# A change to a kernel

A Trainium2 kernel in raw Bass. Each change is traced through the code before it is run; then its result is given, and at the end why.

## The inputs

From the reference program:

~~~python
kernel_name = 'mk_seq_preln_d4_jaxref_r8_82fd76'
~~~

The reference program's inputs, by name, type and shape:

~~~text
L0_attn_x: float32 [2, 1024, 256]
L0_attn_Wq: float32 [256, 256]
L0_attn_bq: float32 [256]
L0_attn_Wk: float32 [256, 256]
L0_attn_bk: float32 [256]
L0_attn_Wv: float32 [256, 256]
L0_attn_bv: float32 [256]
L0_attn_Wo: float32 [256, 256]
L0_attn_bo: float32 [256]
L0_ffn_in_gamma: float32 [256]
L0_ffn_in_beta: float32 [256]
L0_ffn_agg_w: float32 [256, 256]
L0_ffn_agg_b: float32 [256]
L0_ffn_pn_gamma: float32 [256]
L0_ffn_pn_beta: float32 [256]
L0_ffn_d1_w: float32 [256, 1024]
L0_ffn_d1_b: float32 [1024]
L0_ffn_d2_w: float32 [1024, 256]
L0_ffn_d2_b: float32 [256]
L0_ffn_bc_w: float32 [256, 256]
L0_ffn_bc_b: float32 [256]
L0_ffn_gate_w: float32 [256, 256]
L0_ffn_gate_b: float32 [256]
L0_ffn_out_gamma: float32 [256]
L0_ffn_out_beta: float32 [256]
L1_attn_Wq: bfloat16 [4, 256, 256]
L1_attn_bq: bfloat16 [4, 256]
L1_attn_Wk: bfloat16 [4, 256, 256]
L1_attn_bk: bfloat16 [4, 256]
L1_attn_Wv: bfloat16 [4, 256, 256]
L1_attn_bv: bfloat16 [4, 256]
L1_attn_Wo: bfloat16 [4, 256, 256]
L1_attn_bo: bfloat16 [4, 256]
L1_ffn_w_norm: float32 [256]
L1_ffn_w_router: float32 [256, 32]
L1_ffn_w_gate: float32 [32, 256, 176]
L1_ffn_w_up: float32 [32, 256, 176]
L1_ffn_w_down: float32 [32, 176, 256]
L1_ffn_sw_gate: float32 [256, 704]
L1_ffn_sw_up: float32 [256, 704]
L1_ffn_sw_down: float32 [704, 256]
L1_ffn_w_shared_gate: float32 [256, 1]
L2_attn_ln_w: float32 [256]
L2_attn_ln_b: float32 [256]
L2_attn_in_proj_w: float32 [1288, 256]
L2_attn_dt_bias: float32 [8]
L2_attn_A_log: float32 [8]
L2_attn_Dp: float32 [8]
L2_attn_norm_w: float32 [512]
L2_attn_out_proj_w: float32 [256, 512]
L2_attn_fc1_w: float32 [1024, 256]
L2_attn_fc1_b: float32 [1024]
L2_attn_fc2_w: float32 [256, 1024]
L2_attn_fc2_b: float32 [256]
L2_ffn_gate_w: float32 [8, 256]
L2_ffn_expert_gate: float32 [8, 176, 256]
L2_ffn_expert_up: float32 [8, 176, 256]
L2_ffn_expert_down: float32 [8, 256, 176]
L2_ffn_shared_gate: float32 [352, 256]
L2_ffn_shared_up: float32 [352, 256]
L2_ffn_shared_down: float32 [256, 352]
L3_attn_w_qkvz: float32 [8192, 256]
L3_attn_w_ba: float32 [64, 256]
L3_attn_conv_w: float32 [6144, 1, 4]
L3_attn_A_log: float32 [32]
L3_attn_dt_bias: float32 [32]
L3_attn_norm_weight: float32 [64]
L3_attn_w_out: float32 [256, 2048]
L3_ffn_w_gate_up: float32 [2048, 256]
L3_ffn_w_proj: float32 [256, 1024]
~~~

## The kernel

This version passes the check below. Parts that the changes do not touch are left out, as marked.

~~~python
import numpy as np
from contextlib import ExitStack
import concourse.bass as bass
from concourse import mybir
FIRST_STAGE, LAST_STAGE = 0, 7
F32 = mybir.dt.float32
BF16 = mybir.dt.bfloat16
I32 = mybir.dt.int32
U32 = mybir.dt.uint32
ALU = mybir.AluOpType
ACT = mybir.ActivationFunctionType
AX = mybir.AxisListType
P = 128
B, S, H = 2, 1024, 256
T = B * S
NT = T // P
KC = H // P
BANK = 512
# ... lines 19 to 21 left out
        sb = lambda name, shape, dt=F32: es.enter_context(nc.sbuf_tensor(name, shape, dt))
# ... lines 23 to 28 left out
        self.ps = es.enter_context(nc.psum_tensor("ps", [P, 8, BANK], F32))
class Phase:
# ... lines 31 to 41 left out
    def sb(self, name, shape, dt=F32):
        return self.es.enter_context(self.nc.sbuf_tensor(f"{self.tag}_{name}", shape, dt))
    def sem(self, name):
        self.sems.append(self.nc.alloc_semaphore(f"{self.tag}_{name}"))
        return self.sems[-1]
    def block(self):
        return self.es.enter_context(self.nc.Block())
def load_and_constants(core):
    nc = core.nc
    with Phase(core, "init") as ph:
        loaded, filled, shaped = ph.sem("loaded"), ph.sem("filled"), ph.sem("shaped")
# ... lines 53 to 67 left out
def layer_norm(core, tag):
    nc = core.nc
    with Phase(core, tag) as ph:
        stats = ph.sb("stats", [P, NT, 6])
        mv = ph.sb("mean_var", [P, NT, 2])
        std = ph.sb("std", [P, NT])
        rstd = ph.sb("rstd", [P, NT])
        stats_ready, mv_ready, std_ready, rstd_ready = (ph.sem(n) for n in ("stats", "mv", "std", "rstd"))
        h_ready, turned, copied = ph.sem("h"), ph.sem("turned"), ph.sem("copied")
        block = ph.block()
        @block.vector
        def _(dve):
# ... lines 80 to 85 left out
            dve.reciprocal(rstd[:], std[:]).then_inc(rstd_ready, 1)
            dve.wait_ge(rstd_ready, 1)
            for t in range(NT):
                dve.tensor_scalar(core.h[:, t, :], core.x[:, t, :], mv[:, t, 0:1], rstd[:, t:t + 1],
                                  ALU.subtract, ALU.mult).then_inc(h_ready, 1)
        @block.scalar
        def _(act):
            act.wait_ge(mv_ready, NT)
            act.activation(std[:], mv[:, :, 1], ACT.Sqrt, bias=core.eps[:, 0:1]).then_inc(std_ready, 1)
            for u in range(NT // 2):
                act.wait_ge(turned, u + 1)
                act.activation(core.hT[:, :, u * 2 * P:(u + 1) * 2 * P],
                               core.ps[:, u % 4, :].rearrange("p (k n) -> p k n", k=KC), ACT.Copy).then_inc(copied, 1)
# ... lines 99 to 115 left out
def attention0(core):
    nc, ps, hT, dram = core.nc, core.ps, core.hT, core.dram
    with Phase(core, "a0") as ph:
# ... lines 119 to 140 left out
        (const, const2, wload0, wload1, wvload, zeroed, idb, proj, rotd, q_ready, k_ready, qb_ready, kz_ready, vproj, v_done, smax, mx_ready, top_ready,
         filled, freed, scores, probs, pv_done, o_copied, y_done, x_added) = (
            ph.sem(n) for n in names)
# ... lines 144 to 219 left out
        def _(pe):
# ... lines 221 to 359 left out
            for t in range(NT):
                if t >= 8:
                    pe.wait_ge(x_added, t - 7)
# ... lines 363 to 366 left out
        def copy_out(act, w, n):
# ... lines 368 to 370 left out
            act.activation(oun[:, w % 2, :], ps[:, OB, :], ACT.Copy).then_inc(o_copied, 1)
        @block.scalar
        def _(act):
            act.wait_ge(const, 16 * 4)
            for n, (f, i, c) in enumerate(pairs):
                tok = slice(i * BANK, (i + 1) * BANK)
                if c == 0:
                    act.wait_ge(q_ready, n // 2 + 1)
                    act.activation(qbf[:, f, tok], q[:, f, tok], ACT.Copy).then_inc(qb_ready, 1)
                else:
                    act.wait_ge(k_ready, n // 2 + 1)
                    for p in range(PA0):
                        act.activation(kzb[:, f, p, tok], rot[:, n % 3, 0, :], ACT.Copy, scale=par[:, p:p + 1])
                    for p in range(PA0):
                        last = act.activation(kz[:, f, p, tok], rot[:, n % 3, 0, :], ACT.Copy, scale=par[:, p:p + 1])
# ... lines 386 to 399 left out
        def _(dve):
# ... lines 401 to 490 left out
            for t in range(NT):
                dve.wait_ge(y_done, t + 1)
                dve.tensor_tensor(core.x[:, t, :], ps[:, t % 8, 0:H], core.x[:, t, :], ALU.add).then_inc(x_added, 1)
# ... lines 494 to 525 left out
class Chain:
    def __init__(self, eng, sem, base=0):
        self.eng, self.sem, self.base, self.n = eng, sem, base, 0
    def link(self, ins):
        self.n += 1
        ins.then_inc(self.sem, 1)
        self.eng.wait_ge(self.sem, self.base + self.n)
# ... lines 533 to 535 left out
def thought0(core):
    nc, ps, hT, dram = core.nc, core.ps, core.hT, core.dram
    with Phase(core, "f0") as ph:
# ... lines 539 to 546 left out
        th, cen, sq, t = (ph.sb(n, [P, KC, B]) for n in ("th", "cen", "sq", "t"))
        mean, std, rstd = (ph.sb(n, [P, B]) for n in ("mean", "std", "rstd"))
# ... lines 549 to 552 left out
        (load, g_done, gated, summed, squared, var_sum, std_ready, t_ready, lin, a_ready, gelu, dlin, rep_ready, bc_done,
         bc_ready, dve_own, pool_own, o_ready, stat, aggr, so_ready, norm, load_first, sig, biased) = (ph.sem(n) for n in (
             "load", "g_done", "gated", "summed", "squared", "var_sum", "std", "t", "lin", "a", "gelu", "dlin", "rep", "bc_done",
# ... lines 556 to 573 left out
        def _(pe):
# ... lines 575 to 582 left out
            def moments(n, v):
# ... lines 584 to 589 left out
                for k in range(KC):
                    last = pe.matmul(VAR, core.ones[:], sq[:, k, :], start=(k == 0), stop=(k == KC - 1))
# ... lines 592 to 626 left out
        def _(act):
            def gate_copy(s, j):
                act.wait_ge(g_done, 4 * s + j + 1)
                act.activation(gate[:, bass.ds(4 * s + j, 1), :].rearrange("p o n -> p (o n)"), ps[:, j, 0:H],
                               ACT.Copy).then_inc(gated, 1)
            act.wait_ge(var_sum, 1)
            act.activation(std[:], VAR, ACT.Sqrt, bias=core.eps[:, 1:2], scale=1.0 / H).then_inc(std_ready, 1)
            with act.Fori(0, STEPS0) as s:
                act.wait_ge(var_sum, s + 2)
                act.activation(std[:], VAR, ACT.Sqrt, bias=core.eps[:, 1:2], scale=1.0 / H).then_inc(std_ready, 1)
# ... lines 637 to 642 left out
            for c in range(4):
                if c == 1:
                    act.wait_ge(bc_done, 1)
                    act.activation(bcast[:], chain.rearrange("p (b n) -> p b n", b=B), ACT.Copy).then_inc(bc_ready, 1)
# ... lines 647 to 653 left out
        def _(dve):
            dve.wait_ge(load_first, 16 * 3)
            def norm_t(own, n, v, g, b):
                dve.wait_ge(summed, n + 1)
                own.link(dve.tensor_scalar(mean[:], SUM, 1.0 / H, None, ALU.mult))
                own.link(dve.tensor_tensor(cen[:], v, over(mean[:]), ALU.subtract))
                dve.tensor_tensor(sq[:], cen[:], cen[:], ALU.mult).then_inc(squared, 1)
                dve.wait_ge(std_ready, n + 1)
                own.link(dve.reciprocal(rstd[:], std[:]))
# ... lines 663 to 704 left out
            def finish(b):
                tiles = range(b * HALF, (b + 1) * HALF)
                dve.wait_ge(aggr, (b + 1) * HALF)
                for n in tiles:
                    dve.scalar_tensor_tensor(out=o[:, n, :], in0=o[:, n, :], scalar=mv[:, n, 0:1], in1=out_g[:], op0=ALU.subtract,
# ... lines 710 to 754 left out
def attention1(core):
    nc, ps, hT, dram = core.nc, core.ps, core.hT, core.dram
    with Phase(core, "a1") as ph:
# ... lines 758 to 765 left out
        nmax, nbias, rs, rinv = (ph.sb(n, [P, 2]) for n in ("nmax", "nbias", "rs", "rinv"))
        (load0, load, w_ready, wqk_done, wqk_ready, wvo_done, wvo_ready, vec_done, vec_ready, q_done, q_ready, v_done, v_ready, s_done,
         own_dve, nb_ready, p_ready, pn_ready, turned, pT_ready, o_done, o_ready, y_done, x_added) = (ph.sem(n) for n in (
             "load0", "load", "w", "wqk_done", "wqk", "wvo_done", "wvo", "vec_done", "vec", "q_done", "q", "v_done", "v", "s_done",
             "own_dve", "nb", "p", "pn", "turned", "pT", "o_done", "o", "y", "x_added"))
# ... lines 771 to 784 left out
        def _(pe):
# ... lines 786 to 867 left out
            for u in range(NT // 2):
                if u >= 4:
                    pe.wait_ge(x_added, u - 3)
# ... lines 871 to 877 left out
        def _(act):
            def product(l):
                act.wait_ge(wqk_done, l + 1)
                act.activation(wqk[:], ps[:, 0, :].rearrange("p (m n) -> p m n", m=KC), ACT.Copy).then_inc(wqk_ready, 1)
# ... lines 882 to 886 left out
            def layer(l, s):
# ... lines 888 to 892 left out
                if l + 1 < LAYERS1:
                    act.activation(w[:], w16[:, l + 1], ACT.Copy).then_inc(w_ready, 1)
                    act.activation(bias[:], b16[:, l + 1], ACT.Copy).then_inc(w_ready, 1)
# ... lines 896 to 908 left out
            act.activation(w[:], w16[:, 0], ACT.Copy).then_inc(w_ready, 1)
            act.activation(bias[:], b16[:, 0], ACT.Copy).then_inc(w_ready, 1)
# ... lines 911 to 915 left out
        def _(dve):
# ... lines 917 to 924 left out
            def layer(l, s):
# ... lines 926 to 940 left out
                for n in range(NT):
# ... lines 942 to 949 left out
                    own.link(dve.reciprocal(rinv[:, n % 2:n % 2 + 1], rs[:, n % 2:n % 2 + 1]))
                    dve.tensor_scalar(prob[:, n % 2, :], prob[:, n % 2, :], rinv[:, n % 2:n % 2 + 1], None,
# ... lines 952 to 961 left out
            for u in range(NT // 2):
                dve.wait_ge(y_done, u + 1)
                xs = core.x[:, 2 * u:2 * u + 2, :]
                dve.tensor_tensor(xs, ps[:, u % 4, :].rearrange("p (t n) -> p t n", t=2), xs, ALU.add).then_inc(x_added, 1)
# ... lines 966 to 974 left out
SC = len(SM)
EG = 4
# ... lines 977 to 990 left out
def shared_rows(pe, core, blocks, sgu, sd, hid, gu, hid_ready, down, x_added):
    ps, hT = core.ps, core.hT
    for b, tb in enumerate(blocks):
        for c in range(SC):
# ... lines 995 to 1001 left out
            last.then_inc(gu, 1)
        pe.wait_ge(hid_ready, (b + 1) * SC)
        for j in range(4):
            if b >= 1 and j % 2 == 0:
                pe.wait_ge(x_added, 4 * b + j - 2)
            for c in range(SC):
                last = pe.matmul(ps[:, 6 + j // 2, (j % 2) * H:(j % 2 + 1) * H], hid[0:SM[c], b, c, j * P:(j + 1) * P],
# ... lines 1009 to 1011 left out
def shared_silu(act, core, silu, gu, hid_ready, silu_ready):
    for n in range(2 * SC):
        c = n % SC
        act.wait_ge(gu, n + 1)
        if n >= 3:
            act.wait_ge(hid_ready, n - 2)
        act.activation(silu[0:SM[c], n % 3, :], core.ps[0:SM[c], 2 * (n % 3), :], ACT.Silu).then_inc(silu_ready, 1)
def route1(core, rows_in, wv, gidx, sgu, sd, sgate, wgu, wd):
    nc, ps, hT, dram, x1 = core.nc, core.ps, core.hT, core.dram, core.h
    with Phase(core, "r1") as ph:
        wn, wr = ph.sb("wn", [P, H]), ph.sb("wr", [P, KC, E1 + 1])
        before, base = ph.sb("before", [P, P]), ph.sb("base", [P, E1])
        four_t, zero = ph.sb("four_t", [P, NT]), ph.sb("zero", [P, 2048])
        ss, std, rstd = ph.sb("ss", [P, NT]), ph.sb("std", [P, NT]), ph.sb("rstd", [P, NT])
# ... lines 1026 to 1036 left out
        silu, hid = ph.sb("silu", [P, 3, BANK]), ph.sb("hid", [P, 2, SC, BANK])
        (load, zeroed, zero_put, consts, x_h, ss_ready, std_ready, x1_ready, turned, hT_ready, logit, ex_in, ex_ready,
         own_dve, mask_ready, counted, routed, scattered, gu, silu_ready, hid_ready, down, x_added, sg_ready, groups) = (
            ph.sem(n) for n in ("load", "zeroed", "zero_put", "consts", "x_h", "ss", "std", "x1", "turned", "hT", "logit", "ex_in",
                                "ex", "own_dve", "mask", "counted", "routed", "scattered", "gu", "silu", "hid", "down",
                                "x_added", "sg", "groups"))
        block = ph.block()
        NTB = T // BANK
# ... lines 1045 to 1084 left out
        def _(act):
            for t in range(NT):
                act.activation(squares[:, t * H:(t + 1) * H], core.h[:, t, :], ACT.Square, accum_out=ss[:, t:t + 1]).then_inc(ss_ready, 1)
            act.wait_ge(ss_ready, NT)
            act.activation(std[:], ss[:], ACT.Sqrt, bias=core.eps[:, 1:2], scale=1.0 / H).then_inc(std_ready, 1)
            for u in range(NT // 2):
                act.wait_ge(turned, u + 1)
                act.activation(hT[:, :, u * 2 * P:(u + 1) * 2 * P], ps[:, u % 4, :].rearrange("p (k n) -> p k n", k=KC),
                               ACT.Copy).then_inc(hT_ready, 1)
# ... lines 1094 to 1098 left out
            shared_silu(act, core, silu, gu, hid_ready, silu_ready)
        @block.tensor
        def _(pe):
# ... lines 1102 to 1123 left out
            shared_rows(pe, core, range(NTB // 2), sgu, sd, hid, gu, hid_ready, down, x_added)
        @block.vector
        def _(dve):
# ... lines 1127 to 1129 left out
            own.link(dve.reciprocal(rstd[:], std[:]))
# ... lines 1131 to 1141 left out
            for b in range(2):
                dve.tensor_tensor(ex[:, b * HALF:(b + 1) * HALF, :], half_logits(b)[:, :, 0:E1],
                                  each(lmax[:, b * HALF:(b + 1) * HALF]), ALU.subtract).then_inc(ex_in, 1)
# ... lines 1145 to 1160 left out
            own.link(dve.tensor_tensor(cnt[:], cnt[:], each(four_t[:]), ALU.subtract))
# ... lines 1162 to 1188 left out
            for tb in range(NTB // 2):
                for c in range(SC):
                    n = tb * SC + c
                    dve.wait_ge(silu_ready, n + 1)
                    dve.tensor_tensor(hid[0:SM[c], tb, c, :], ps[0:SM[c], 2 * (n % 3) + 1, :], silu[0:SM[c], n % 3, :],
                                      ALU.mult).then_inc(hid_ready, 1)
                for j in range(4):
                    t = 4 * tb + j
                    dve.wait_ge(down, t // 2 + 1)
                    dve.scalar_tensor_tensor(out=core.x[:, t, :], in0=ps[:, 6 + j // 2, (j % 2) * H:(j % 2 + 1) * H],
                                             scalar=sgate[:, t:t + 1], in1=core.x[:, t, :], op0=ALU.mult,
                                             op1=ALU.add).then_inc(x_added, 1)
def expert_rows1(core, rows_in, rows_out, wgu, wd):
    nc, ps, dram = core.nc, core.ps, core.dram
    with Phase(core, "e1") as ph:
        xe, xeT = ph.sb("xe", [P, 2, EG, H]), ph.sb("xeT", [P, EG, KC, P])
        silu, hid = ph.sb("silu", [FH1, EG, 2, P]), ph.sb("hid", [FH1, EG, 2, P])
        y = ph.sb("y", [P, 2, EG, H])
        loaded = [ph.sem("loaded0"), ph.sem("loaded1")]
        y_free = [ph.sem("y_free0"), ph.sem("y_free1")]
        turned, xT_ready, gu, silu_ready, hid_ready, down, y_ready = (
            ph.sem(n) for n in ("turned", "xT", "gu", "silu", "hid", "down", "y"))
# ... lines 1211 to 1228 left out
        def _(pe):
            with pe.Fori(0, NG // 2) as i:
                for s in range(2):
# ... lines 1232 to 1239 left out
                    for e in range(EG):
# ... lines 1241 to 1246 left out
                        last.then_inc(gu, 1)
                    for e in range(EG):
# ... lines 1249 to 1251 left out
                        for q in range(2):
                            last = pe.matmul(ps[:, 6 + e // 2, (e % 2) * H:(e % 2 + 1) * H], hid[:, e, q, :], wd[:, s, e, q, :],
# ... lines 1254 to 1256 left out
        def _(act):
# ... lines 1258 to 1260 left out
            with act.Fori(0, NG // 2) as i:
                for s in range(2):
                    n = 2 * i + s
                    for e in range(EG):
                        act.wait_ge(gu, EG * n + e + 1)
                        act.activation(silu[:, e, :, :], ps[0:FH1, 2 + e, 0:2 * P].rearrange("p (q n) -> p q n", q=2),
# ... lines 1267 to 1269 left out
                    act.activation(y[:, s].rearrange("p e n -> p (e n)"), ps[:, 6:8, :].rearrange("p a n -> p (a n)"),
                                   ACT.Copy).then_inc(y_ready, 1)
# ... lines 1272 to 1276 left out
        def _(dve):
            with dve.Fori(0, NG // 2) as i:
                for s in range(2):
# ... lines 1280 to 1283 left out
                    for e in range(EG):
                        dve.wait_ge(silu_ready, EG * n + e + 1)
                        dve.tensor_tensor(hid[:, e, :, :], ps[0:FH1, 2 + e, 2 * P:4 * P].rearrange("p (q n) -> p q n", q=2),
                                          silu[:, e, :, :], ALU.mult).then_inc(hid_ready, 1)
def combine1(core, rows_out, wv, gidx, sgu, sd, sgate):
    nc, ps = core.nc, core.ps
    RING = 8
    with Phase(core, "c1") as ph:
        row = ph.sb("row", [P, RING, H])
        silu, hid = ph.sb("silu", [P, 3, BANK]), ph.sb("hid", [P, 2, SC, BANK])
        fetched = [ph.sem(f"fetched{i}") for i in range(RING)]
        added, gu, silu_ready, hid_ready, down, x_added = (ph.sem(n) for n in ("added", "gu", "silu", "hid", "down", "x_added"))
        block = ph.block()
        NTB = T // BANK
        blocks = range(NTB // 2, NTB)
        @block.gpsimd
        def _(pool):
            for n in range(NT * TOP1):
                t, r = n // TOP1, n % TOP1
                if n >= RING:
                    pool.wait_ge(added, n - RING + 1)
# ... lines 1305 to 1308 left out
        def _(pe):
            shared_rows(pe, core, blocks, sgu, sd, hid, gu, hid_ready, down, x_added)
        @block.scalar
        def _(act):
            shared_silu(act, core, silu, gu, hid_ready, silu_ready)
        @block.vector
        def _(dve):
            def add_rows(t):
                for r in range(TOP1):
                    n = t * TOP1 + r
                    dve.wait_ge(fetched[n % RING], 16 * (n // RING + 1))
                    if r >= 1:
                        dve.wait_ge(added, n)
                    elif t >= NT // 2:
                        dve.wait_ge(x_added, t - NT // 2 + 1)
                    dve.scalar_tensor_tensor(out=core.x[:, t, :], in0=row[:, n % RING, :], scalar=wv[:, r, t:t + 1],
                                             in1=core.x[:, t, :], op0=ALU.mult, op1=ALU.add).then_inc(added, 1)
            for b, tb in enumerate(blocks):
                for c in range(SC):
                    n = b * SC + c
                    dve.wait_ge(silu_ready, n + 1)
                    dve.tensor_tensor(hid[0:SM[c], b, c, :], ps[0:SM[c], 2 * (n % 3) + 1, :], silu[0:SM[c], n % 3, :],
                                      ALU.mult).then_inc(hid_ready, 1)
                    add_rows(n)
                for j in range(4):
                    t = 4 * tb + j
                    dve.wait_ge(down, 2 * b + j // 2 + 1)
                    dve.scalar_tensor_tensor(out=core.x[:, t, :], in0=ps[:, 6 + j // 2, (j % 2) * H:(j % 2 + 1) * H],
                                             scalar=sgate[:, t:t + 1], in1=core.x[:, t, :], op0=ALU.mult,
                                             op1=ALU.add).then_inc(x_added, 1)
# ... lines 1339 to 1360 left out
def affine_norm2(core):
    nc, ps, dram, h = core.nc, core.ps, core.dram, core.h
    with Phase(core, "n2") as ph:
        w, b = ph.sb("w", [P, H]), ph.sb("b", [P, H])
        stats, mv = ph.sb("stats", [P, NT, 6]), ph.sb("mv", [P, NT, 2])
        std, rstd = ph.sb("std", [P, NT]), ph.sb("rstd", [P, NT])
        load, stat, aggr, std_ready, own_dve, x_h, centred, scaled, h_ready, turned, copied = (
            ph.sem(n) for n in ("load", "stat", "aggr", "std", "own_dve", "x_h", "centred", "scaled", "h", "turned", "copied"))
# ... lines 1369 to 1378 left out
        def _(dve):
# ... lines 1380 to 1386 left out
            own.link(dve.reciprocal(rstd[:], std[:]))
            dve.wait_ge(load, 32)
            for t in range(NT + 2):
                if t < NT:
                    dve.wait_ge(x_h, t + 1)
                    dve.tensor_scalar(h[:, t, :], h[:, t, :], mv[:, t, 0:1], rstd[:, t:t + 1], ALU.subtract,
# ... lines 1393 to 1400 left out
        def _(act):
            act.wait_ge(aggr, NT)
            act.activation(std[:], mv[:, :, 1], ACT.Sqrt, bias=core.eps[:, 0:1]).then_inc(std_ready, 1)
            for u in range(NT // 2):
                act.wait_ge(turned, u + 1)
                act.activation(core.hT[:, :, u * 2 * P:(u + 1) * 2 * P],
                               ps[:, u % 4, :].rearrange("p (k n) -> p k n", k=KC), ACT.Copy).then_inc(copied, 1)
# ... lines 1408 to 1418 left out
def scan_mlp2(core):
    nc, ps, hT, dram = core.nc, core.ps, core.hT, core.dram
    with Phase(core, "c2") as ph:
# ... lines 1422 to 1430 left out
        upto, after = ph.sb("upto", [P, P]), ph.sb("after", [P, P])
# ... lines 1432 to 1438 left out
        inter, y, sq = ph.sb("inter", [P, 2, DI2]), ph.sb("y", [P, 2, DI2]), ph.sb("sq", [P, 2, DI2])
        yT = ph.sb("yT", [P, 3, DI2])
        ss, std, rstd = ph.sb("ss", [P, NT]), ph.sb("std", [P, NT]), ph.sb("rstd", [P, NT])
        hid = core.h[:].rearrange("p t n -> p (t n)").rearrange("p (a m n) -> p a m n", a=2, m=MC2)
        (load_tok, load, load_mlp, const, tokp, tok_r, dt_e, dt_r, dA_r, bcp, bc_r, gp, g_r, own_dve, seg_in, segp,
         dec_e, cbp, m_r, x_r, xp_r, intra, interp, upd, inter_r, st_r, y_r, y2_r, ss_r, sd_r, na_r,
         ring_p, evicted, out_p, x_added, biased, op_r) = (ph.sem(n) for n in (
             "load_tok", "load", "load_mlp", "const", "tokp", "tok", "dt_e", "dt", "dA", "bcp", "bc", "gp", "g", "own_dve", "seg_in", "segp",
             "dec_e", "cbp", "m", "x", "xp", "intra", "interp", "upd", "inter", "st", "y", "y2", "ss", "sd", "na",
             "ring", "evicted", "out_p", "x_added", "biased", "op"))
# ... lines 1449 to 1515 left out
        def _(pe):
# ... lines 1517 to 1603 left out
            def outputs(i):
                if i >= 2:
                    pe.wait_ge(x_added, i - 1)
# ... lines 1607 to 1611 left out
                if 0 <= i - 1 < NT:
                    n = i - 1
                    pe.wait_ge(evicted, slot["up", n // 2, 3] + 1)
                    for m in range(MC2):
                        last = pe.matmul(ps[:, OUT, 0:H], hid[:, n // 2 % 2, m, n % 2 * P:(n % 2 + 1) * P], f2[:, m, :],
                                         start=(m == 0), stop=(m == MC2 - 1))
                last.then_inc(out_p, 1)
# ... lines 1619 to 1664 left out
        def _(act):
            def turned_copy(n):
# ... lines 1667 to 1669 left out
                if c == 0:
                    for g in range(KV2):
                        last = act.activation(bT[64 * g:64 * g + 64, g, cols], ps[64 * g:64 * g + 64, 4 + n % 4, :], ACT.Copy)
                else:
                    last = act.activation(cT[:, c - 1, cols], ps[:, 4 + n % 4, :], ACT.Copy)
# ... lines 1675 to 1684 left out
            def up_gelu(j, q):
                act.wait_ge(ring_p, slot["up", j, q] + 1)
                if j >= 2:
                    act.wait_ge(out_p, 2 * j - 2)
                for i in range(2):
                    m = 2 * q + i
                    last = act.activation(hid[:, j % 2, m, :], ps[:, bank("up", j, q), i * B * P:(i + 1) * B * P], ACT.Gelu_apprx_tanh,
# ... lines 1692 to 1698 left out
            def turn_copy(n):
                act.wait_ge(ring_p, slot["turn", n] + 1)
                if n >= 3:
                    act.wait_ge(out_p, n - 1)
                act.activation(yT[:, n % 3, :], ps[:, bank("turn", n), :], ACT.Copy).then_inc(evicted, 1)
            def square(n):
# ... lines 1705 to 1707 left out
                act.activation(sq[:, n % 2, :], y[:, n % 2, :], ACT.Square, accum_out=ss[:, n:n + 1]).then_inc(ss_r, 1)
            def root(n):
                act.wait_ge(ss_r, n + 1)
                act.activation(std[:, n:n + 1], ss[:, n:n + 1], ACT.Sqrt, bias=core.eps[:, 0:1], scale=1.0 / DI2).then_inc(sd_r, 1)
            for t in range(NT):
                act.wait_ge(tokp, t + 1)
                act.activation(tok[:, t, :], ps[:, t % 4, 0:2 * P], ACT.Copy).then_inc(tok_r, 1)
# ... lines 1715 to 1750 left out
        def _(dve):
# ... lines 1752 to 1763 left out
            def residuals(i):
                dve.wait_ge(out_p, i)
# ... lines 1766 to 1769 left out
                if 0 <= i - 2 < NT:
                    n, t = i - 2, order[i - 2]
                    dve.wait_ge(sd_r, n + 1)
                    own.link(dve.reciprocal(rstd[:, n:n + 1], std[:, n:n + 1]))
                    last = dve.scalar_tensor_tensor(out=core.x[:, t, :], in0=ps[:, OUT, H:2 * H], scalar=rstd[:, n:n + 1],
                                                    in1=core.x[:, t, :], op0=ALU.mult, op1=ALU.add)
                last.then_inc(x_added, 1)
# ... lines 1777 to 1864 left out
def experts2(core):
    nc, ps, hT, dram = core.nc, core.ps, core.hT, core.dram
    NTB = T // BANK
    with Phase(core, "e2") as ph:
# ... lines 1869 to 1875 left out
        rest, part = ph.sb("rest", [P, NT, E2]), ph.sb("part", [P, NT, E2], BF16)
        wT = ph.sb("wT", [P, T], BF16)
        silu, hid = ph.sb("silu", [P, 2, BANK]), ph.sb("hid", [P, 2, RC2, BANK])
        (load_r, load, const, logit, ex_in, ex_r, own_dve, w_r, turned, wT_r, gu, silu_r, wsp, hid_r, down, x_added) = (
            ph.sem(n) for n in ("load_r", "load", "const", "logit", "ex_in", "ex", "own_dve", "w", "turned", "wT", "gu", "silu", "wsp",
                                "hid", "down", "x"))
# ... lines 1882 to 1897 left out
        def _(pe):
# ... lines 1899 to 1904 left out
            def gate_up(n):
# ... lines 1906 to 1911 left out
                last.then_inc(gu, 1)
# ... lines 1913 to 1924 left out
            for tb in range(NTB + 1):
                if tb < NTB:
                    tok = slice(tb * BANK, (tb + 1) * BANK)
                    for c in range(RC2):
                        n, m = tb * RC2 + c, RM2[c]
                        if n >= 2:
                            pe.wait_ge(hid_r, n - 1)
# ... lines 1932 to 1934 left out
                if tb >= 1:
                    pe.wait_ge(hid_r, tb * RC2)
                    for j in range(4):
                        t = 4 * (tb - 1) + j
                        if t >= 2:
                            pe.wait_ge(x_added, t - 1)
                        for c in range(RC2):
                            last = pe.matmul(ps[:, 6 + t % 2, 0:H], hid[0:RM2[c], (tb - 1) % 2, c, j * P:(j + 1) * P],
# ... lines 1943 to 1945 left out
        def _(act):
            act.wait_ge(ex_in, 1)
            act.activation(ex[:], ex[:], ACT.Exp).then_inc(ex_r, 1)
            def gate_silu(n):
                m = RM2[n % RC2]
                act.wait_ge(gu, n + 1)
                if n >= 2:
                    act.wait_ge(hid_r, n - 1)
                act.activation(silu[0:m, n % 2, :], ps[0:m, 3 * (n % 2), :], ACT.Silu).then_inc(silu_r, 1)
            gate_silu(0)
            gate_silu(1)
            for q in range(4):
                act.wait_ge(turned, q + 1)
                act.activation(wT[:, q * BANK:(q + 1) * BANK], ps[:, 6 + q % 2, :], ACT.Copy).then_inc(wT_r, 1)
            for n in range(2, NTB * RC2):
                gate_silu(n)
        @block.vector
        def _(dve):
# ... lines 1964 to 1968 left out
            dve.tensor_tensor(ex[:], lg, each(lmax[:]), ALU.subtract).then_inc(ex_in, 1)
# ... lines 1970 to 1985 left out
            own.link(dve.tensor_tensor(rest[:], ex[:], each(linv[:]), ALU.mult))
            for n in range(PARTS2):
                own.link(dve.tensor_copy(part[:], rest[:]))
                last = dve.tensor_copy(w[:, :, n * W2 + 1:(n + 1) * W2], part[:])
                if n < PARTS2 - 1:
                    own.link(dve.tensor_tensor(rest[:], rest[:], part[:], ALU.subtract))
            last.then_inc(w_r, 1)
            for tb in range(NTB + 1):
                for c in range(RC2):
                    if tb < NTB:
                        n, m = tb * RC2 + c, RM2[c]
                        dve.wait_ge(silu_r, n + 1)
                        if tb >= 2:
                            dve.wait_ge(down, 4 * (tb - 1))
                        d = hid[0:m, tb % 2, c, :]
                        own.link(dve.tensor_tensor(d, ps[0:m, 3 * (n % 2) + 1, :], silu[0:m, n % 2, :], ALU.mult))
                        dve.wait_ge(wsp, n + 1)
                        dve.tensor_tensor(d, ps[0:m, 3 * (n % 2) + 2, :], d, ALU.mult).then_inc(hid_r, 1)
                if tb >= 1:
                    for j in range(4):
                        t = 4 * (tb - 1) + j
                        dve.wait_ge(down, t + 1)
                        dve.tensor_tensor(core.x[:, t, :], ps[:, 6 + t % 2, 0:H], core.x[:, t, :], ALU.add).then_inc(x_added, 1)
# ... lines 2009 to 2047 left out
def gates3(core, ct, beta, gl, eg, egr, gcs):
    nc, ps, hT, dram = core.nc, core.ps, core.hT, core.dram
    with Phase(core, "b3") as ph:
        wba, dtb, na = ph.sb("wba", [P, KC, 4 * PAIRS3]), ph.sb("dtb", [4 * PAIRS3, 1]), ph.sb("na", [P, PAIRS3])
        z = ph.sb("z", [4 * PAIRS3, T])
        load, zp, zd, bap, beta_r, va_r, own, mag_r, ln_r, na_r, gl_r, sums, e_r = (
            ph.sem(n) for n in ("load", "zp", "zd", "bap", "beta", "va", "own", "mag", "ln", "na", "gl", "sums", "e"))
# ... lines 2055 to 2097 left out
        def _(act):
# ... lines 2099 to 2115 left out
            act.activation(flat(eg), flat(eg), ACT.Copy, scale=-1.0).then_inc(e_r, 1)
            act.wait_ge(e_r, 6)
        @block.vector
        def _(dve):
# ... lines 2120 to 2131 left out
            dve.tensor_tensor(flat(egr), flat(eg), flat(gl), ALU.subtract).then_inc(mag_r, 1)
# ... lines 2133 to 2138 left out
def heads3(core, ct, beta, gl, eg, egr, gcs):
    nc, ps, hT, dram = core.nc, core.ps, core.hT, core.dram
    with Phase(core, "h3") as ph:
# ... lines 2142 to 2154 left out
        nT, sq = compact("nT"), compact("sq")
# ... lines 2156 to 2158 left out
        rs = sq
        sqo = sq[:].rearrange("p c n -> p (c n)")
# ... lines 2161 to 2170 left out
        (load, wkload, wqload, wvload, wzload, woload, const, proj, ev, pz, zv, cv_d, gm_d, trk, trv, ksq_d, own, sse_d,
         sqv_r, bep_d, k_ev, v_ev, seg, dec_d, db_d, eg_p, egx, qe_d, qsq_d, kk, nt_d, at_d,
         nc_d, nc3_d, xt_d, nq_d, nd_d, sub, xm_d, xd_d, nx, y_d, y4_d, xy, x_d, tt, xtx, uw_p, w_d, u_d, wk, mt_d, pt_d,
         s_p, s_d, loc, o_p, o_d, sqo_d, sqa, ms_p, lnd, rs_d, rz, on_d, y_p, xa) = (ph.sem(n) for n in names)
# ... lines 2175 to 2251 left out
        def _(pool):
# ... lines 2253 to 2269 left out
            def solve(f):
# ... lines 2271 to 2276 left out
                for k in range(DB3 - 1):
# ... lines 2278 to 2283 left out
                    c.link(pool.tensor_tensor(target, target, part, ALU.subtract))
# ... lines 2285 to 2344 left out
        def _(pe):
            pe.wait_ge(const, 3)
            def hold(sem, value):
                pe.wait_ge(sem, value)
# ... lines 2349 to 2660 left out
        def _(act):
            act.wait_ge(load, 32)
            def projected(p, m):
# ... lines 2664 to 2670 left out
                act.activation(raw[:, kind, half(tb)], src, ACT.Copy)
                act.activation(cv[:, kind, half(tb)], src, ACT.Copy, scale=tap(pr, kind, TAPS3 - 1)).then_inc(ev, 1)
# ... lines 2673 to 2676 left out
            def key_squares(f):
                n = f[0]
                for a in range(2):
                    act.wait_ge(k_ev, 3 * n + 1) if a else act.wait_ge(trk, n + 1)
                    act.activation(flat(ksq[:])[:, half(a)], ps[:, B3 + a, :], ACT.Square).then_inc(ksq_d, 1)
# ... lines 2682 to 2698 left out
            def query_squares(f, h, t=None):
# ... lines 2700 to 2703 left out
                act.activation(qsq[rows(1 - h), b, :], cv[rows(h), 1, :], ACT.Square, scale=QSCALE).then_inc(qsq_d, 1)
            def compacted(f):
                n, pr, b = f
                act.wait_ge(nt_d, 2 * n + 2)
                for r in range(3):
                    act.activation(y[quarter(r), :, :], nT[quarter(r), :, side(r)], ACT.Copy).then_inc(nc_d, 1)
# ... lines 2710 to 2719 left out
            def inverse_pieces(f):
# ... lines 2721 to 2723 left out
                act.activation(y[quarter(1), :, :], small(BELOWB)[quarter(1)], ACT.Copy).then_inc(y4_d, 1)
                act.wait_ge(x_d, 2 * n + 2)
                for r in (0, 2):
                    act.activation(xT[quarter(r), :, side(r)], xx[quarter(r), 1, :, :], ACT.Copy).then_inc(xtx, 1)
                act.wait_ge(tt, n + 1)
                act.activation(xT[quarter(0), :, DB2:HALF], small(ABOVEB)[quarter(0)], ACT.Copy, scale=-1.0).then_inc(xtx, 1)
# ... lines 2730 to 2743 left out
            def step(t, u, f, p):
                n, pr, b = u
                def parts(g):
                    act.wait_ge(uw_p, 2 * n + g + 1)
                    act.activation(parted(wc[:, grp(g), :]), wide(UW[g])[:, :, :, 1, :], ACT.Copy).then_inc(w_d, 1)
                    act.activation(parted(u_[:, grp(g), :]), wide(UW[g])[:, :, :, 0, :], ACT.Copy).then_inc(u_d, 1)
# ... lines 2750 to 2757 left out
                parts(0)
                parts(1)
                if f:
                    act.wait_ge(sse_d, f[0] + 1)
                for g in range(2):
# ... lines 2763 to 2765 left out
                    act.activation(parted(mT[:, grp(g), :]), wide(UW[g])[:, :, :, 0, :], ACT.Copy).then_inc(mt_d, 1)
# ... lines 2767 to 2793 left out
            def outputs(t, a):
# ... lines 2795 to 2798 left out
                act.activation(chunks(o[:], a), src, ACT.Copy).then_inc(o_d, 1)
                act.activation(chunks(sqo, a), src, ACT.Square).then_inc(sqo_d, 1)
# ... lines 2801 to 2807 left out
        def _(dve):
# ... lines 2809 to 2884 left out
            def refined(f, k):
                dve.wait_ge(xy, 2 * f[0] + k + 1)
                dve.tensor_tensor(xx[:, k], xx[:, k], small((ZB, ZTB)[k]), ALU.subtract).then_inc(x_d, 1)
# ... lines 2888 to 2977 left out
    wba = g("w_ba").reshape(PAIRS3, 2, 2, H).transpose(3, 1, 2, 0).reshape(KC, P, 4 * PAIRS3).transpose(1, 0, 2)
    dtb = np.zeros((2, 2, PAIRS3), np.float32)
    dtb[:, 1] = g("dt_bias").reshape(PAIRS3, 2).T
    dtb = dtb.reshape(4 * PAIRS3, 1)
    c = np.zeros((P, NCONST3), np.float32)
    r = np.arange(P)
    same = (r[:, None] // CH3) == (r[None, :] // CH3)
    c[:, UPTO] = same & (r[:, None] <= r[None, :])
    c[:, AFTER] = same & (r[:, None] > r[None, :])
    c[:, SUM] = same
    c[:, BLK] = same / DK3
    p, q = (r % CH3)[:, None], np.arange(HALF)[None, :]
    c[:, LE] = p <= q
    c[:, I64] = p == q
    c[:, NOTYET] = np.where(q < p, -1.0e30, 0.0)
    c[:, MLO] = (r[:, None] % DB2 >= DB3) & (np.arange(DB2)[None, :] < DB3)
    c[:, EYE3] = np.eye(DB3).reshape(-1)
    c[:, SIDE3] = (r[:, None] // DB3) % 2 == np.arange(2)[None, :]
    c[:, EPSO] = DK3 * 1e-6 * 1e-6
    return {"d3_w": w, "d3_cw": cw, "d3_wba": wba, "d3_dtb": dtb, "d3_alog": g("A_log").reshape(PAIRS3, 2).T, "d3_const": c,
            "d3_nw": np.concatenate([g("norm_weight")] * 2)[:, None],
            "d3_wo": g("w_out").T.reshape(PAIRS3, 2, DK3, H)[:, ::-1].reshape(PAIRS3, P, H)}
HID3 = 4 * H
MC3 = HID3 // P
GRP3 = 64
PARTS3 = 3
NGU3 = 2 * HID3 // P
W3 = NGU3 * H + KC * HID3
NQ3 = 4
WQ3 = W3 // NQ3
class Quantize3:
    LINKS = 10
    def __init__(self, core, ph):
        self.core = core
        self.raw = ph.sb("t3_raw", [P, WQ3])
        self.w, self.hi, self.lo = (ph.sb(f"t3_{n}", [P, WQ3], BF16) for n in ("w", "hi", "lo"))
        self.mean, self.thr = ph.sb("t3_mean", [P, WQ3 // GRP3]), ph.sb("t3_thr", [P, WQ3 // GRP3])
        self.scale = ph.sb("t3_scale", [P, WQ3 // GRP3], BF16)
        self.loaded, self.cast, self.own, self.ready = (ph.sem(f"t3_{n}") for n in ("loaded", "cast", "own", "ready"))
        self.kept = ph.sem("t3_kept")
        core.t3_q = core.nc.dram_tensor("t3_q", [P, W3], BF16).ap()
    def transfers(self, sp):
        piece = lambda ap, i: ap[:, bass.ds(i * WQ3, WQ3)]
        source, kept = self.core.dram["t3_w"], self.core.t3_q
        sp.sem_inc(self.kept, 16)
        sp.dma_start(self.raw[:], piece(source, 0)).then_inc(self.loaded, 16)
        with sp.Fori(1, NQ3) as i:
            sp.wait_ge(self.cast, i)
            sp.dma_start(self.raw[:], piece(source, i)).then_inc(self.loaded, 16)
            sp.wait_ge(self.ready, i)
            sp.dma_start(piece(kept, i - 1), self.hi[:]).then_inc(self.kept, 16)
        sp.wait_ge(self.ready, NQ3)
        sp.dma_start(piece(kept, NQ3 - 1), self.hi[:]).then_inc(self.kept, 16)
        sp.wait_ge(self.kept, 16 * NQ3 + 16)
    def quantize(self, dve, i):
        raw, w, hi, lo, mean, scale, thr = self.raw, self.w, self.hi, self.lo, self.mean, self.scale, self.thr
        c = Chain(dve, self.own, self.LINKS * i)
        groups = lambda v: v[:].rearrange("p (g n) -> p g n", n=GRP3)
        each = lambda v: v[:].unsqueeze(2).broadcast_to([P, WQ3 // GRP3, GRP3])
        dve.wait_ge(self.loaded, 16 * i + 16)
        dve.tensor_copy(w[:], raw[:]).then_inc(self.cast, 1)
        dve.wait_ge(self.cast, i + 1)
        c.link(dve.tensor_reduce(mean[:], groups(w), AX.X, ALU.add, apply_absolute_value=True))
        c.link(dve.tensor_scalar(scale[:], mean[:], 1.0 / GRP3, None, ALU.mult))
        c.link(dve.tensor_scalar(scale[:], scale[:], 1e-8, None, ALU.max))
        c.link(dve.tensor_scalar(thr[:], scale[:], 257.0 / 512.0, None, ALU.mult))
        dve.wait_ge(self.kept, 16 * i + 16)
        c.link(dve.tensor_tensor(groups(hi), groups(w), each(thr), ALU.is_gt))
        c.link(dve.tensor_scalar(thr[:], thr[:], -1.0, None, ALU.mult))
        c.link(dve.tensor_tensor(groups(lo), groups(w), each(thr), ALU.is_lt))
        c.link(dve.tensor_tensor(hi[:], hi[:], lo[:], ALU.subtract))
        c.link(dve.tensor_tensor(groups(hi), groups(hi), each(scale), ALU.mult))
        c.link(dve.tensor_tensor(hi[:], hi[:], w[:], ALU.subtract))
        dve.tensor_tensor(hi[:], hi[:], w[:], ALU.add).then_inc(self.ready, 1)
        assert c.n == self.LINKS
def ternary3(core):
    nc, ps = core.nc, core.ps
    NTB = T // BANK
    NG = NGU3 * H
    PIECES = 3
# ... lines 3058 to 3073 stand in the diff
        SPLITS = 2 * PARTS3 - 1
        psb = ps[:].rearrange("p a n -> p (a n)").bitcast(BF16).rearrange("p (a n) -> p a n", a=8)
        rest = core.h[:].rearrange("p t n -> p (t n)").rearrange("p (k t) -> p k t", k=KC)
        @block.sync
        def _(sp):
            for i, load in enumerate(loads):
                piece = slice(i * W3 // PIECES, (i + 1) * W3 // PIECES)
                sp.dma_start(hi[:, piece], core.t3_q[:, piece]).then_inc(load, 16)
            for t in range(0, NT, 2):
                sp.wait_ge(x_added, t + 2)
                sp.dma_start(core.dram["out"][:, t:t + 2, :], core.x[:, t:t + 2, :]).then_inc(stored, 16)
            sp.wait_ge(stored, 16 * NT // 2)
        @block.tensor
        def _(pe):
            pe.wait_ge(idb, 1)
            for u in range(NU):
                if u % (NU // PIECES) == 0:
                    pe.wait_ge(loads[u // (NU // PIECES)], 16)
                if u >= 4:
                    pe.wait_ge(copied, u - 3)
                for j in range(4):
                    kind, i, k = turns[4 * u + j]
                    o = i * H + k * P if kind == 0 else NG + i * HID3 + k * P
                    last = pe.transpose(psb[:, 4 + u % 4, j * P:(j + 1) * P], hi[:, o:o + P], identb[:])
                last.then_inc(turned, 1)
            pe.wait_ge(copied, NU)
            for tb in range(NTB + 1):
                if tb < NTB:
                    pe.wait_ge(split, SPLITS * (tb + 1))
                    for m in range(MC3):
                        n = tb * MC3 + m
                        if n >= 2:
                            pe.wait_ge(hid_r, n - 1)
                        for s in range(2):
                            for i in range(KC * PARTS3):
                                k, part = i // PARTS3, i % PARTS3
                                last = pe.matmul(ps[:, 2 * (n % 2) + s, :], wgu[:, k, s * HID3 + m * P:s * HID3 + (m + 1) * P],
                                                 hp[:, part, k, tb * BANK:(tb + 1) * BANK], start=(i == 0),
                                                 stop=(i == KC * PARTS3 - 1))
                        last.then_inc(gu, 1)
                if tb >= 1:
                    q = tb - 1
                    pe.wait_ge(added, tb * (MC3 - 1))
                    if q >= 1:
                        pe.wait_ge(std_r, q)
# ... lines 3119 to 3144 stand in the diff
                tb, m = n // MC3, n % MC3
# ... lines 3146 to 3152 stand in the diff
                               scale=1.0 / HID3).then_inc(std_r, 1)
            for u in range(NU):
                kind, i, k = turns[4 * u]
                act.wait_ge(turned, u + 1)
                if kind == 0:
                    act.activation(wgu[:, :, i * P:(i + 2) * P].rearrange("p k (i n) -> p i k n", i=2),
                                   psb[:, 4 + u % 4, 0:BANK].rearrange("p (i k n) -> p i k n", i=2, k=KC), ACT.Copy).then_inc(copied, 1)
                else:
                    act.activation(wp[:, k:k + 2, :].rearrange("p k n -> p (k n)"), psb[:, 4 + u % 4, 0:BANK],
                                   ACT.Copy).then_inc(copied, 1)
            for n in range(NTB * MC3):
                tb, m = n // MC3, n % MC3
                act.wait_ge(gu, n + 1)
                if n >= 3:
                    act.wait_ge(hid_r, n - 2)
                act.activation(silu[:, n % 3, :], ps[:, 2 * (n % 2), :], ACT.Silu).then_inc(silu_r, 1)
                if n >= 1:
                    square(n - 1)
                if m == MC3 - 1 and tb >= 1:
                    root(tb - 1)
            square(NTB * MC3 - 1)
            root(NTB - 1)
        @block.vector
        def _(dve):
            def part(tb, i):
                n, cols = i // 2, slice(tb * BANK, (tb + 1) * BANK)
                value = core.hT[:, :, cols] if n == 0 else rest[:, :, cols]
                if i >= 1:
                    dve.wait_ge(split, SPLITS * tb + i)
                if i % 2 == 0:
# ... lines 3183 to 3188 stand in the diff
                if tb < NTB:
# ... lines 3190 to 3201 stand in the diff
                    dve.reciprocal(rinv[:, 4 * q:4 * q + 4], std[:, 4 * q:4 * q + 4]).then_inc(rinv_r, 1)
                    dve.wait_ge(rinv_r, q + 1)
                    for t in range(4 * q, 4 * q + 4):
                        dve.wait_ge(out_p, t + 1)
                        dve.scalar_tensor_tensor(out=core.x[:, t, :], in0=ps[:, 5 + t % 2, 0:H], scalar=rinv[:, t:t + 1],
                                                 in1=core.x[:, t, :], op0=ALU.mult, op1=ALU.add).then_inc(x_added, 1)
def layout_ternary3(a):
    rows = lambda w: w.reshape(-1, P, w.shape[1]).transpose(1, 0, 2).reshape(P, -1)
    return {"t3_w": np.concatenate([rows(a["L3_ffn_w_gate_up"]), rows(a["L3_ffn_w_proj"])], 1)}
STAGES = [[attention0], [thought0], [attention1], [experts1], [mixer2], [experts2], [attention3], [ternary3]]
LAYOUTS = [layout_attention0, layout_thought0, layout_attention1, layout_experts1, layout_mixer2, layout_experts2,
           layout_attention3, layout_ternary3]
def program(nc, dram):
    with ExitStack() as es:
        core = Core(nc, es, dram)
        load_and_constants(core)
        for n, stage in enumerate(STAGES):
            if FIRST_STAGE <= n <= LAST_STAGE:
                layer_norm(core, f"ln{n}")
                for step in stage:
                    step(core)
def kernel(**inputs):
    import concourse.bacc as _bacc
    from concourse import mybir as _mybir
    from concourse.bass_utils import run_bass_kernel_spmd as _run
    a = {k: np.asarray(v) for k, v in inputs.items()}
    arrays = {"x": np.ascontiguousarray(a["L0_attn_x"].reshape(NT, P, H).transpose(1, 0, 2))}
    for n, layout in enumerate(LAYOUTS):
        if FIRST_STAGE <= n <= LAST_STAGE:
            arrays.update(layout(a))
    nc = _bacc.Bacc("TRN2", target_bir_lowering=False, num_devices=1)
    dram, sent = {}, {}
    for name, v in arrays.items():
        sent[f"in_{name}"] = np.ascontiguousarray(v)
        dram[name] = nc.dram_tensor(f"in_{name}", v.shape, _mybir.dt.from_np(v.dtype), kind="ExternalInput").ap()
    dram["out"] = nc.dram_tensor("out_x", (P, NT, H), _mybir.dt.float32, kind="ExternalOutput").ap()
    program(nc, dram)
    r = _run(nc, [sent], core_ids=[0])
    return np.ascontiguousarray(r.results[0]["out_x"].reshape(P, NT, H).transpose(1, 0, 2)).reshape(B, S, H)
~~~

## The check

Each version is built for the chip and then run in the instruction-level simulator with its race detector on. The run must end, and the outputs must be finite and agree with the reference within bounds. A version can fail by a data race, a semaphore race, a deadlock, NaN or inf, wrong values, a read of memory that it has not written, or a refusal by the build. The simulator fills memory that was never written with NaN and refuses most reads of bytes that still belong to an earlier tile.

## Change 1, to the kernel above

~~~diff
--- before.py
+++ after.py
@@ -3058,16 +3058,17 @@
     with Phase(core, "t3") as ph:
         wgu = ph.sb("wgu", [P, KC, 2 * HID3], BF16)
         hp = ph.sb("hp", [P, PARTS3, KC, T], BF16)
-        wp = ph.sb("wp", [P, MC3, H])
+        wp = ph.sb("wp", [P, MC3, H], BF16)
         hi = ph.sb("hi", [P, W3], BF16)
         identb = ph.sb("identb", [P, P], BF16)
-        silu, hid, sq = ph.sb("silu", [P, 3, BANK]), ph.sb("hid", [P, 2, MC3, BANK]), ph.sb("sq", [P, 2, MC3, BANK])
+        silu, hid, sq = ph.sb("silu", [P, 3, BANK]), ph.sb("hid", [P, MC3, BANK]), ph.sb("sq", [P, 2, MC3, BANK])
+        parts = ph.sb("parts", [P, 2, PARTS3, MC3, BANK], BF16)
         total = ph.sb("total", [P, 2, BANK])
         std, rinv = ph.sb("std", [P, NT]), ph.sb("rinv", [P, NT])
         loads = [ph.sem(f"load{i}") for i in range(PIECES)]
         idb, turned, copied, split, stored = (ph.sem(n) for n in ("idb", "turned", "copied", "split", "stored"))
-        gu, silu_r, hid_r, sq_r, added, ssum, std_r, rinv_r, out_p, x_added = (
-            ph.sem(n) for n in ("gu", "silu", "hid", "sq", "added", "ssum", "std", "rinv", "out", "x"))
+        gu, silu_r, hid_r, sq_r, added, ssum, std_r, rinv_r, out_p, x_added, high_r, rest_r, mid_r, low_r = (
+            ph.sem(n) for n in ("gu", "silu", "hid", "sq", "added", "ssum", "std", "rinv", "out", "x", "high", "rest", "mid", "low"))
         block = ph.block()
         turns = [(0, i, k) for i in range(NGU3) for k in range(KC)] + [(1, i, k) for k in range(MC3) for i in range(KC)]
         NU = len(turns) // 4
@@ -3119,26 +3120,33 @@
                     for j in range(4):
                         last = pe.matmul(ps[:, 4, j:j + 1], total[:, q % 2, j * P:(j + 1) * P], core.ones[:, 0:1], start=True, stop=True)
                     last.then_inc(ssum, 1)
+                    pe.wait_ge(low_r, MC3 * tb)
                     for j in range(4):
                         t = 4 * q + j
                         if t >= 2:
                             pe.wait_ge(x_added, t - 1)
-                        for m in range(MC3):
-                            last = pe.matmul(ps[:, 5 + t % 2, 0:H], hid[:, q % 2, m, j * P:(j + 1) * P], wp[:, m, :],
-                                             start=(m == 0), stop=(m == MC3 - 1))
+                        for i in range(MC3 * PARTS3):
+                            m, n = i // PARTS3, i % PARTS3
+                            last = pe.matmul(ps[:, 5 + t % 2, 0:H], parts[:, q % 2, n, m, j * P:(j + 1) * P], wp[:, m, :],
+                                             start=(i == 0), stop=(i == MC3 * PARTS3 - 1))
                         last.then_inc(out_p, 1)
         @block.gpsimd
         def _(pool):
             pool.tensor_copy(identb[:], core.ident[:]).then_inc(idb, 1)
-            for tb in range(NTB):
-                for m in range(1, MC3):
-                    pool.wait_ge(sq_r, tb * MC3 + m + 1)
+            for n in range(NTB * MC3):
+                tb, m = n // MC3, n % MC3
+                if m >= 1:
+                    pool.wait_ge(sq_r, n + 1)
                     if m == 1 and tb >= 2:
                         pool.wait_ge(ssum, tb - 1)
                     if m > 1:
                         pool.wait_ge(added, tb * (MC3 - 1) + m - 1)
                     pool.tensor_tensor(total[:, tb % 2, :], total[:, tb % 2, :] if m > 1 else sq[:, tb % 2, 0, :], sq[:, tb % 2, m, :],
                                        ALU.add).then_inc(added, 1)
+                pool.wait_ge(rest_r, n + 1)
+                pool.tensor_copy(parts[:, tb % 2, 1, m, :], hid[:, m, :]).then_inc(mid_r, 1)
+                pool.wait_ge(mid_r, n + 1)
+                pool.tensor_tensor(parts[:, tb % 2, 2, m, :], hid[:, m, :], parts[:, tb % 2, 1, m, :], ALU.subtract).then_inc(low_r, 1)
         @block.scalar
         def _(act):
             def square(n):
@@ -3146,7 +3154,10 @@
                 act.wait_ge(hid_r, n + 1)
                 if tb >= 2:
                     act.wait_ge(added, (tb - 1) * (MC3 - 1))
-                act.activation(sq[:, tb % 2, m, :], hid[:, tb % 2, m, :], ACT.Square).then_inc(sq_r, 1)
+                act.activation(sq[:, tb % 2, m, :], hid[:, m, :], ACT.Square).then_inc(sq_r, 1)
+                if tb >= 2:
+                    act.wait_ge(out_p, 4 * (tb - 1))
+                act.activation(parts[:, tb % 2, 0, m, :], hid[:, m, :], ACT.Copy).then_inc(high_r, 1)
             def root(q):
                 act.wait_ge(ssum, q + 1)
                 act.activation(std[:, 4 * q:4 * q + 4], ps[:, 4, 0:4], ACT.Sqrt, bias=core.eps[:, 2:3],
@@ -3183,6 +3194,10 @@
                     dve.tensor_copy(hp[:, n, :, cols], value).then_inc(split, 1)
                 else:
                     dve.tensor_tensor(rest[:, :, cols], value, hp[:, n, :, cols], ALU.subtract).then_inc(split, 1)
+            def remainder(n):
+                m = n % MC3
+                dve.wait_ge(high_r, n + 1)
+                dve.tensor_tensor(hid[:, m, :], hid[:, m, :], parts[:, n // MC3 % 2, 0, m, :], ALU.subtract).then_inc(rest_r, 1)
             for i in range(SPLITS):
                 part(0, i)
             for tb in range(NTB + 1):
@@ -3190,12 +3205,15 @@
                     for m in range(MC3):
                         n = tb * MC3 + m
                         dve.wait_ge(silu_r, n + 1)
-                        if tb >= 2:
-                            dve.wait_ge(out_p, 4 * (tb - 1))
-                        dve.tensor_tensor(hid[:, tb % 2, m, :], ps[:, 2 * (n % 2) + 1, :], silu[:, n % 3, :],
+                        if tb >= 1:
+                            dve.wait_ge(low_r, n - MC3 + 1)
+                        dve.tensor_tensor(hid[:, m, :], ps[:, 2 * (n % 2) + 1, :], silu[:, n % 3, :],
                                           ALU.mult).then_inc(hid_r, 1)
+                        if m >= 1:
+                            remainder(n - 1)
                         if m < SPLITS and tb + 1 < NTB:
                             part(tb + 1, m)
+                    remainder(tb * MC3 + MC3 - 1)
                 if tb >= 1:
                     q = tb - 1
                     dve.wait_ge(std_r, q + 1)
~~~

### Trace

1. Diff, hunk by hunk.
   - Buffers: `wp` becomes BF16. `hid` becomes single-buffered `[P, MC3, BANK]`. `parts` is new, `[P, 2, 3, 8, 512]` BF16. Four semaphores are new: `high_r`, `rest_r`, `mid_r`, `low_r`.
   - PE: `pe.wait_ge(low_r, MC3 * tb)` is added, and the down projection reads `parts` over 24 products into banks 5 and 6.
   - Pool: the loop is flattened over n. It keeps the `total` adds and gains the writes of `parts[..1..]` and `parts[..2..]`.
   - ACT: `square(n)` also waits on `out_p` when tb >= 2, and writes `parts[..0..]` with `high_r`.
   - DVE: `remainder(n)` is new. The `hid` write now waits on `low_r` instead of `out_p`. `remainder(n - 1)` follows each m >= 1, and `remainder(tb * MC3 + MC3 - 1)` follows the m loop.

2. Space, per partition in bytes. W3 = 16*256 + 2*1024 = 6144.
   - Phase: wgu 8192, hp 24576, wp 4096, hi 12288, identb 256, silu 6144, hid 16384, sq 32768, parts 49152, total 4096, std and rinv 128. Sum 158080.
   - Core: x, h and hT take 16384 each, which is 49152; ident and ones take about 1024, plus eps. Sum about 208270.
   - The Trainium skill's SBUF page leaves about 208 KiB = 212992 usable, so roughly 4700 remain. The core's allocation lines are left out, but the buffers named in the printed code fit.

3. Operands. `parts` and `wp` are both BF16 in the matmul. The output is `ps[:, 5 + t % 2, 0:H]`, 256 fp32 columns inside one bank. The Pool instructions touch only `parts`, `hid`, `total` and `sq`, all SBUF. The `wp` copies read `psb` as BF16 from PSUM and write BF16 to SBUF. Nothing here is illegal.

4. Do the three pieces and the reuse of `hid` order properly?
   - For block n, DVE writes `hid` (`hid_r` n+1). ACT squares it and copies it (`high_r` n+1), in a strict FIFO queue.
   - DVE subtracts after `dve.wait_ge(high_r, n + 1)` and raises `rest_r`. Pool copies after `rest_r` n+1, waits `mid_r` n+1, subtracts, and raises `low_r` n+1.
   - The rewrite of slot m at n+8 waits `low_r` >= n+1, from `n - MC3 + 1`. For n = 8 that is 1. This follows both Pool reads, and through `rest_r` and `high_r` the ACT reads.
   - PE reads of `parts` for q wait `low_r` 8*(q+1), which covers all three pieces.
   - Rewrites of `parts` at tb = 2 start with ACT's wait on `out_p` >= 4. The Pool writes come later through `high_r` and `rest_r`. No unordered pair appears.

5. First trips, tb = 0.
   - PE issues gate-up n = 0 and 1, then waits `hid_r` n-1 for later n. ACT does silu(0), then silu(1), square(0) (`high_r` 1), and so on.
   - DVE writes hid 0, takes part(1, 0), writes hid 1, then `remainder(0)` waits `high_r` 1. That needs silu(1) before it on ACT, hence `gu` 2, which PE gives without any `hid_r` wait.
   - In the middle, `remainder(n-1)` waits `high_r` n. ACT reaches it after silu(n), and DVE has already seen silu(n) for its hid write. It proceeds.

6. Last remainder of tb = 0: `remainder(7)` waits `high_r` 8.
   - ACT issues `square(7)` only in loop trip n = 8, after `act.wait_ge(gu, 9)` and silu(8).
   - PE has no down projection at tb = 0, since `if tb >= 1:` is false. It goes to tb = 1, where `split` >= 10 is needed. DVE issued part(1, 0..4) during m = 0..4, so that is met. Gate-up 8 waits `hid_r` 7, also met.
   - `gu` reaches 9, ACT performs square(7), `high_r` reaches 8, and DVE continues. This one closes.

7. Last remainder of tb = 1: does the same route exist for `remainder(15)`, which waits `high_r` 16?
   - `square(15)` is issued in ACT trip n = 16, after `act.wait_ge(gu, n + 1)`, that is `gu` >= 17. The trailing `square(NTB * MC3 - 1)` is square(31), so no other call supplies it.
   - `gu` 17 comes from PE's gate-up n = 16, at the start of tb = 2. PE must first finish the down projection of tb = 1, q = 0.

8. PE in that down projection.
   - `added` >= 7: Pool supplies it from block 0.
   - The std_r wait is skipped, since q = 0. The `total` products raise `ssum` to 1.
   - `low_r` >= 8 needs `rest_r` 8, which is `remainder(7)`, already done in step 6.
   - t = 0 and t = 1 issue without waiting and `out_p` reaches 2. For t = 2, `pe.wait_ge(x_added, t - 1)` demands `x_added` >= 1.

9. Who raises `x_added`? Only DVE's `scalar_tensor_tensor` in `if tb >= 1:`, for t = 4*q onwards, q = 0. In DVE program order this block stands after `remainder(tb * MC3 + MC3 - 1)`, which at tb = 1 is `remainder(15)`. No x_added increment of this phase precedes it. A wait blocks the whole DVE stream.

10. The cycle is therefore: DVE waits `high_r` 16; ACT waits `gu` 17; PE waits `x_added` 1; DVE holds that increment behind its wait.
    - Pool cannot help: it finishes block 14 and then waits `rest_r` 16, also DVE's.
    - SP waits `x_added` 2 before its first store.

11. Was this closed before the change? DVE went from the hid write of n = 15 straight to `std_r` >= 1. ACT supplies that in trip n = 15 by root(0), after silu(15) and square(14), with `ssum` 1 already given. Then `x_added` rose and PE went on. So the added `remainder` call is what joins the three queues, and no timing avoids it.

12. Remaining places.
    - ACT's `out_p` >= 4*(tb-1) wait for tb = 2 sits behind the stall.
    - Precision: three BF16 pieces restore nearly all of fp32, and `wp` held ternary weights already rounded to BF16 in `hi`. Values look sound.
    - The new semaphores each have one incrementing engine and rising waits.

13. Weighing. Space, operand legality, buffer reuse and values raise no fault up to the stall. The cycle at tb = 1 is certain on every schedule, because it rests only on program order and on counts from printed lines. The forecast is that the run stops in the last phase with DVE, ACT and PE waiting on each other.

Verdict before the run: it deadlocks (chance of passing: 3 in 100).

### Result

The version deadlocked.

~~~text
DeadlockException: Deadlock detected!
simulate(): machine quiescent with 42 timeline(s) still parked — deadlock:
  core 0 I-48236: parked on SemWait { wait: SyncWait { sync_type: semaphore, id: 117, ant_name: Some("t3_x"), wait_mode: sem_ge_imm, wait_value: Some(2), wait_reg: None }, receive_overhead_ns: 0 }
  core 0 I-48578: parked on SemWait { wait: SyncWait { sync_type: semaphore, id: 117, ant_name: Some("t3_x"), wait_mode: sem_ge_imm, wait_value: Some(1), wait_reg: None }, receive_overhead_ns: 29 }
~~~

## Trying a fix

Steps 7 to 10 found this. Of the two printed waits, `t3_x` at 1 is PE's `x_added` wait for t = 2 and `t3_x` at 2 is SP's first store. The end-of-block `remainder` must follow the residual adds that release PE, yet precede the next block.

~~~diff
--- before.py
+++ after.py
@@ -3214,5 +3214,4 @@
                         if m < SPLITS and tb + 1 < NTB:
                             part(tb + 1, m)
-                    remainder(tb * MC3 + MC3 - 1)
                 if tb >= 1:
                     q = tb - 1
@@ -3224,4 +3223,6 @@
                         dve.scalar_tensor_tensor(out=core.x[:, t, :], in0=ps[:, 5 + t % 2, 0:H], scalar=rinv[:, t:t + 1],
                                                  in1=core.x[:, t, :], op0=ALU.mult, op1=ALU.add).then_inc(x_added, 1)
+                if tb < NTB:
+                    remainder(tb * MC3 + MC3 - 1)
 def layout_ternary3(a):
     rows = lambda w: w.reshape(-1, P, w.shape[1]).transpose(1, 0, 2).reshape(P, -1)
~~~

At tb = 1 the residual adds for q = 0 need `std_r` 1 and `low_r` 8, both obtainable before `remainder(15)`. They let PE finish and raise `gu` to 17, so `high_r` reaches 16. Blocks 2 and 3 repeat this; `remainder(31)` follows the trailing `square(31)` and precedes the adds for q = 3, which need `low_r` 32. Counts and space stay the same. The remaining risk is a race or value fault that the stall hid. Chance of passing: 92 in 100.

The patched version passed the check.

The pass confirms that the run ends within the bounds with no race reported; the patched version was not run on a chip. The patch cures the cycle and keeps the three pieces and the single `hid`. For tb >= 1 the last subtract, and Pool's pieces from it, now stand behind four residual adds.

The cause says that the call must "precede the next block". It need not: the write of n = 16 reuses slot 0, and besides `silu_r` 17 it waits only for `low_r` 9.

## Why change 1 failed

The rule that decides the case: a queue must not wait for an increment that another queue issues only after work which needs a later increment of the first queue. It comes from in-order issue on DVE, ACT and PE, since a wait holds everything behind it. Before the change, DVE had no wait for `high_r` between its last `hid` write and the residual adds, so nothing closed the circle.

A chip would hang too (not run): the Trainium skill's page on debugging hangs lists an unsatisfiable set of semaphore waits as a cause.

The trace in hindsight. Steps 7 to 9 decided it. Step 6 rightly cleared tb = 0, where no down projection intervenes, and step 11 rightly compared the order before the change.

Step 10 is false where it says that Pool "then waits `rest_r` 16, also DVE's". At n = 15, m is 7, so `pool.wait_ge(sq_r, n + 1)`, value 16, comes first, and ACT's `square(15)` must meet it. Pool is still no way out. Step 3's list of what Pool touches omits `identb` and `core.ident`, from `pool.tensor_copy(identb[:], core.ident[:])`; the verdict does not rest on it.

Step 2 rested on left-out core allocations; the simulator ran, so space did not stop the build. The first result leaves step 12's view on precision open, but the patched version keeps the three-piece split and agrees with the reference within the bounds.

To carry over. When a change adds a wait on a queue, look at the increments that the queue issues after it, and check whether the awaited increment stands behind work that needs one of them. Here it was issued one trip later, behind a stage that the first block does not have, so trace the first block that has that stage as well.
